# A change to a kernel

A Trainium2 kernel in raw Bass. Each change is traced through the code before it is run; then its result is given, and at the end why.

## The inputs

From the reference program:

~~~python
kernel_name = 'mk_conv_preact_d1_conv_nchw128_846b3b'
_drawn_inputs = setup_inputs
def setup_inputs(seed: int = 0):
    np.random.seed(seed)
    _w = jnp.asarray
    def _rec_inputs():
        import jax
        import jax.numpy as jnp
        _gk = jax.random.key(seed)
        x = -0.0001142 + 0.9999 * jax.random.normal(jax.random.fold_in(_gk, 1), (64, 128, 36, 100), jnp.float32)
        return x
    x = _rec_inputs()
    def _L0_conv_setup():
        import jax, jax.numpy as jnp
        import numpy as np
        B, C, H, W = (64, 128, 36, 100)
        KSZ = 9
        PAD = 4
        key = jax.random.key(seed)
        k1, k2 = jax.random.split(key, 2)
        x = jax.random.normal(k1, (B, C, H, W), dtype=jnp.float32)
        kernel = jax.random.normal(k2, (C, KSZ, 1, C), dtype=jnp.float32) * 0.02
        bias = jnp.zeros((C,), dtype=jnp.float32)
        return {'x': x, 'kernel': kernel, 'bias': bias}
    _L0_conv_all = _L0_conv_setup()
    _L0_conv_in = {k: v for k, v in _L0_conv_all.items() if k in ('kernel', 'bias', )}
    del _L0_conv_all
    return {
        "x": x,
        "L0_conv_kernel": _L0_conv_in["kernel"],
        "L0_conv_bias": _L0_conv_in["bias"],
    }
def setup_inputs(seed=0):
    import zlib
    import numpy as np
    out = dict(_drawn_inputs(seed))
    spreads = {'L0_conv_bias': (0.0, 0.1)}
    factors = {}
    for name, (base, spread) in spreads.items():
        noise = np.random.default_rng([zlib.crc32(name.encode()), seed]).standard_normal(out[name].shape)
        drawn = base * np.exp(spread * noise) if base else spread * noise
        out[name] = jnp.asarray(drawn.astype(out[name].dtype))
    for name, factor in factors.items():
        out[name] = (out[name] * factor).astype(out[name].dtype)
    return out
~~~

## The kernel

This version passes the check below.

~~~python
import concourse.bass as bass
from concourse import mybir
from contextlib import ExitStack
def conv_scan_kernel(nc: bass.Bass, x: bass.AP, taps: bass.AP, bias: bass.AP, out: bass.AP):
    f32 = mybir.dt.float32
    f32r = mybir.dt.float32r
    ALU = mybir.AluOpType
    ACT = mybir.ActivationFunctionType
    IMAGES, C, H, W = x.shape
    TAPS = taps.shape[1]
    PAD = TAPS // 2
    NORM_GROUP = 4
    EPS = 1e-5
    G = 5
    GROUPS = -(-IMAGES // G)
    HALF = H // 2
    CHUNK = HALF // 2
    STATS_ROWS = (3, 3 + G)
    COLS = G * W
    U = W // 2
    PAIRS = TAPS // 2
    Q = W + 2 * PAD
    V = Q // 2
    YOUNG_SLOTS, OLD_SLOTS = 3, 5
    BN = CHUNK * W // 2
    BN_PER_IMAGE = 4 * 2
    EVEN_W, ODD_W, SUM_W, LAST_W = 0, PAIRS, 2 * PAIRS, 3 * PAIRS
    WEIGHTS = 3 * PAIRS + 1
    CHAINS = ("young", "old")
    x_view = x.rearrange("b c h w -> c b (h w)")
    out_view = out.rearrange("b c h w -> c b (h w)")
    def first_image(g):
        return 0 if isinstance(g, int) and g == 0 else g * G - (G * GROUPS - IMAGES)
    ctx = ExitStack()
    with ctx:
        def sb(name, shape, dt=f32):
            return ctx.enter_context(nc.sbuf_tensor(name, shape, dt))
        def sem(name):
            return ctx.enter_context(nc.semaphore(name))
        def pair_of(make, name):
            return {c: make(f"{name}_{c}") for c in CHAINS}
        x_young = sb("x_young", [C, YOUNG_SLOTS, G, CHUNK * W])
        x_old = sb("x_old", [C, OLD_SLOTS, G, CHUNK * W])
        x_ring = {"young": (x_young, YOUNG_SLOTS), "old": (x_old, OLD_SLOTS)}
        w_high = sb("w_high", [C, WEIGHTS, C], f32r)
        w_low = sb("w_low", [C, WEIGHTS, C], f32r)
        bias_col = sb("bias_col", [C, 1])
        y = pair_of(lambda n: sb(n, [C, COLS]), "y")
        shared = pair_of(lambda n: sb(n, [C, G * U]), "shared")
        x_norm = pair_of(lambda n: sb(n, [C, COLS]), "x_norm")
        qd_row = sb("qd_row", [C, 2, G, Q])
        q_row, d_row = qd_row[:, 0, :, :], qd_row[:, 1, :, :]
        high = pair_of(lambda n: sb(n, [C, 2, 2, G, V], f32r), "high")
        low = pair_of(lambda n: sb(n, [C, 2, 2, G, V], f32r), "low")
        group_mean = sb("group_mean", [C, C])
        bn = sb("bn", [C, G, BN_PER_IMAGE * 6])
        mean_var = sb("mean_var", [C, G, 2])
        stat = sb("stat", [C, 6, G])
        norm = pair_of(lambda n: sb(n, [C, 2, G]), "norm")
        y_ps = pair_of(lambda n: ctx.enter_context(nc.psum_tensor(n, [C, 512], f32)), "y_ps")
        sum_ps = pair_of(lambda n: ctx.enter_context(nc.psum_tensor(n, [C, 512], f32)), "sum_ps")
        stat_ps = ctx.enter_context(nc.psum_tensor("stat_ps", [C, 2, G], f32))
        spare = x_young[:, YOUNG_SLOTS - 1, :, :].rearrange("p g n -> p (g n)")
        w_raw = spare[:, 0:TAPS * C].rearrange("p (k o) -> p k o", k=TAPS)
        w_sum = spare[:, TAPS * C:(TAPS + PAIRS) * C].rearrange("p (k o) -> p k o", k=PAIRS)
        weights_loaded = sem("weights_loaded")
        first_loaded = [sem(f"first_loaded{n}") for n in range(4)]
        chunk_loaded = pair_of(sem, "chunk_loaded")
        chunk_stored = pair_of(sem, "chunk_stored")
        mask_cleared = sem("mask_cleared")
        mask_ready = sem("mask_ready")
        pads_cleared = sem("pads_cleared")
        sums_made = sem("sums_made")
        high_made = sem("high_made")
        weights_ready = sem("weights_ready")
        sum_done = pair_of(sem, "sum_done")
        y_done = pair_of(sem, "y_done")
        shared_ready = pair_of(sem, "shared_ready")
        norm_ready = pair_of(sem, "norm_ready")
        y_ready = pair_of(sem, "y_ready")
        q_ready = pair_of(sem, "q_ready")
        d_ready = pair_of(sem, "d_ready")
        high_ready = pair_of(sem, "high_ready")
        low_ready = pair_of(sem, "low_ready")
        row_final = pair_of(sem, "row_final")
        bn_taken = sem("bn_taken")
        stats_step = sem("stats_step")
        newton = sem("newton")
        mean_in = sem("mean_in")
        mean_out = sem("mean_out")
        var_in = sem("var_in")
        var_out = sem("var_out")
        var_eps = sem("var_eps")
        root_ready = sem("root_ready")
        scales_ready = sem("scales_ready")
        block = ctx.enter_context(nc.Block())
        def chunk_of(chain, phase):
            ring, slots = x_ring[chain]
            return (phase if chain == "young" else phase - 2) % slots
        def x_row(chain, slot, r):
            ring, _ = x_ring[chain]
            return ring[:, bass.ds(slot, 1), :, bass.ds(r * W, W)].rearrange("p s g w -> p (s g) w")
        def by_image(a):
            return a[:, :].rearrange("p (g w) -> p g w", g=G)
        S0, V0, VN = PAD - 2, (PAD - 2) // 2, U + 1
        def by_parity(part):
            return qd_row[:, part, :, S0:S0 + 2 * VN].rearrange("p g (v two) -> p two g v", two=2)
        def operand(a, part):
            return a[:, :, part, :, V0:V0 + VN]
        Q_PART, D_PART = -1, 0
        STAT_STEPS = 6
        @block.sync
        def _(sp):
            sp.dma_start(w_raw, taps.rearrange("c k one o -> c k (one o)")).then_inc(weights_loaded, 16)
            sp.dma_start(bias_col[:, :], bias.rearrange("(c one) -> c one", one=1)).then_inc(weights_loaded, 16)
            def load(chain, phase, group, k, done):
                ring, slots = x_ring[chain]
                row = k * CHUNK + (HALF if chain == "old" else 0)
                sp.dma_start(
                    ring[:, bass.ds(phase % slots, 1), :, :].rearrange("p s g n -> p (s g) n"),
                    x_view[:, bass.ds(first_image(group), G), row * W:(row + CHUNK) * W],
                ).then_inc(done, 16)
            for k in range(2):
                load("young", k, 0, k, first_loaded[2 * k])
                load("old", k, 0, k, first_loaded[2 * k + 1])
            def store(chain, phase, group, k):
                ring, slots = x_ring[chain]
                row = k * CHUNK + (HALF if chain == "old" else 0)
                sp.dma_start(
                    out_view[:, bass.ds(first_image(group), G), row * W:(row + CHUNK) * W],
                    ring[:, bass.ds(chunk_of(chain, phase), 1), :, :].rearrange("p s g n -> p (s g) n"),
                ).then_inc(chunk_stored[chain], 16)
            def period(i, young, old, ahead):
                for k in range(2):
                    p = 2 * i + k
                    if ahead:
                        if isinstance(i, int) and p == 0:
                            sp.wait_ge(weights_ready, 1)
                        else:
                            sp.wait_ge(chunk_stored["young"], 16 * p)
                        if not isinstance(i, int) or p > 2:
                            sp.wait_ge(chunk_stored["old"], 16 * (p - 2))
                        load("young", p + 2, i + 1, k, chunk_loaded["young"])
                        load("old", p + 2, i + 1, k, chunk_loaded["old"])
                    if young:
                        sp.wait_ge(row_final["young"], HALF * i + CHUNK * (k + 1))
                        store("young", p, i, k)
                    if old:
                        sp.wait_ge(row_final["old"], HALF * (i - 1) + CHUNK * (k + 1))
                        store("old", p, i - 1, k)
            period(0, True, False, True)
            period(1, True, True, True)
            with sp.Fori(2, GROUPS - 1) as i:
                period(i, True, True, True)
            period(GROUPS - 1, True, True, False)
            period(GROUPS, False, True, False)
            sp.wait_ge(chunk_stored["young"], 16 * 2 * GROUPS)
            sp.wait_ge(chunk_stored["old"], 16 * 2 * GROUPS)
        @block.gpsimd
        def _(pool):
            nc.gpsimd.memset(group_mean[:, :], 1.0 / NORM_GROUP).then_inc(mask_cleared, 1)
            blocks = group_mean[:, :].rearrange("p (a b) -> p a b", b=NORM_GROUP)
            pool.wait_ge(mask_cleared, 1)
            nc.gpsimd.affine_select(out=blocks, in_=blocks, compare_op=ALU.is_ge, fill=0.0, base=0,
                                    pattern=[[-NORM_GROUP, C // NORM_GROUP], [0, NORM_GROUP]],
                                    channel_multiplier=1).then_inc(mask_cleared, 1)
            pool.wait_ge(mask_cleared, 2)
            nc.gpsimd.affine_select(out=blocks, in_=blocks, compare_op=ALU.is_ge, fill=0.0,
                                    base=NORM_GROUP - 1,
                                    pattern=[[NORM_GROUP, C // NORM_GROUP], [0, NORM_GROUP]],
                                    channel_multiplier=-1).then_inc(mask_ready, 1)
        @block.tensor
        def _(pe):
            def products(bank, weight, moving, start=False, stop=False):
                return nc.tensor.matmul(bank, weight, moving, start=start, stop=stop,
                                        skip_group_check=True)
            def row(c, n):
                even, odd = y_ps[c][:, 0:G * U], y_ps[c][:, G * U:COLS]
                both, total = y_ps[c][:, 0:COLS], sum_ps[c][:, 0:G * U]
                def shared_sum(w, moving, start=False, stop=False):
                    for j in range(PAIRS):
                        last = products(total, w[:, SUM_W + j, :], moving[:, 1, 0, :, j:j + U],
                                        start and j == 0, stop and j == PAIRS - 1)
                    return last
                def last_tap(w, moving, start=False):
                    products(both, w[:, LAST_W, :], moving[:, :, 0, :, PAIRS:PAIRS + U], start)
                def differences(w, moving, stop=False):
                    for j in range(PAIRS):
                        products(even, w[:, EVEN_W + j, :], moving[:, 0, 1, :, j:j + U])
                        last = products(odd, w[:, ODD_W + j, :], moving[:, 1, 1, :, j:j + U],
                                        stop=stop and j == PAIRS - 1)
                    return last
                pe.wait_ge(high_ready[c], 2 * n + Q_PART)
                shared_sum(w_high, high[c], start=True)
                last_tap(w_high, high[c], start=True)
                shared_sum(w_low, high[c])
                last_tap(w_low, high[c])
                pe.wait_ge(low_ready[c], 2 * n + Q_PART)
                shared_sum(w_high, low[c], stop=True).then_inc(sum_done[c], 1)
                last_tap(w_high, low[c])
                pe.wait_ge(high_ready[c], 2 * n + D_PART)
                differences(w_high, high[c])
                differences(w_low, high[c])
                pe.wait_ge(low_ready[c], 2 * n + D_PART)
                differences(w_high, low[c], stop=True).then_inc(y_done[c], 1)
            def average_means(g):
                pe.wait_ge(mean_in, g)
                nc.tensor.matmul(stat_ps[:, 0, :], group_mean[:, :], stat[:, 0, :],
                                 start=True, stop=True).then_inc(mean_out, 1)
            def average_variances(g):
                pe.wait_ge(var_in, g)
                nc.tensor.matmul(stat_ps[:, 1, :], group_mean[:, :], stat[:, 1, :],
                                 start=True, stop=True).then_inc(var_out, 1)
            pe.wait_ge(mask_ready, 1)
            average_means(1)
            average_variances(1)
            pe.wait_ge(weights_ready, 1)
            def period(i, young, old, ahead):
                for k in range(2):
                    with pe.Fori(0, CHUNK - 1) as r:
                        plain(i, k, r, young, old)
                    if k == 1 and ahead:
                        average_means(i + 2)
                        if young:
                            row("young", HALF * i + HALF)
                        average_variances(i + 2)
                        if old:
                            row("old", HALF * (i - 1) + HALF)
                    else:
                        plain(i, k, CHUNK - 1, young, old)
            def plain(i, k, r, young, old):
                if young:
                    row("young", HALF * i + CHUNK * k + r + 1)
                if old:
                    row("old", HALF * (i - 1) + CHUNK * k + r + 1)
            period(0, True, False, True)
            with pe.Fori(1, GROUPS - 1) as i:
                period(i, True, True, True)
            period(GROUPS - 1, True, True, False)
            period(GROUPS, False, True, False)
        @block.scalar
        def _(act):
            def normalise(c, slot, r, scales):
                row = x_row(c, slot, r)
                for b in range(G):
                    last = nc.scalar.activation(by_image(x_norm[c])[:, b, :], row[:, b, :], ACT.Identity,
                                                scale=norm[scales][:, 0, b:b + 1],
                                                bias=norm[scales][:, 1, b:b + 1])
                last.then_inc(norm_ready[c], 1)
            def high_parts(c, n):
                for part, ready in enumerate((q_ready, d_ready)):
                    act.wait_ge(ready[c], n)
                    nc.scalar.activation(operand(high[c], part), by_parity(part),
                                         ACT.Copy).then_inc(high_ready[c], 1)
            def share(c, n):
                act.wait_ge(sum_done[c], n)
                nc.scalar.activation(shared[c][:, :], sum_ps[c][:, 0:G * U], ACT.Identity,
                                     bias=bias_col[:, 0:1]).then_inc(shared_ready[c], 1)
            def roots(g):
                act.wait_ge(var_eps, g)
                nc.scalar.activation(stat[:, 3, :], stat[:, 2, :], ACT.Sqrt).then_inc(root_ready, 1)
            roots(1)
            act.wait_ge(weights_loaded, 32)
            act.wait_ge(scales_ready, 1)
            act.wait_ge(pads_cleared, 1)
            normalise("young", 0, 0, "young")
            high_parts("young", 1)
            share("young", 1)
            normalise("young", 0, 1, "young")
            def period(i, young, old, ahead):
                for k in range(2):
                    p = 2 * i + k
                    ny, no = HALF * i + CHUNK * k + 1, HALF * (i - 1) + CHUNK * k + 1
                    def step(r, y_next, o_next):
                        if young:
                            high_parts("young", ny + r + 1)
                            share(*(("old", no + r) if old else ("young", ny + r + 1)))
                            if y_next:
                                normalise("young", *y_next)
                        if old:
                            high_parts("old", no + r + 1)
                            share(*(("young", ny + r + 1) if young else ("old", no + r + 1)))
                        if o_next:
                            normalise("old", *o_next)
                    def rows(slot_phase, r, on, c):
                        return (chunk_of(c, slot_phase), r, c) if on else None
                    with act.Fori(0, CHUNK - 2) as r:
                        step(r, rows(p, r + 2, young, "young"), rows(p, r + 2, old, "old"))
                    if k == 0:
                        for r in (CHUNK - 2, CHUNK - 1):
                            step(r, rows(p + 1, r + 2 - CHUNK, young, "young"),
                                 rows(p + 1, r + 2 - CHUNK, old, "old"))
                        continue
                    r = CHUNK - 2
                    step(r, None, (chunk_of("old", p + 1), 0, "young") if young else None)
                    r = CHUNK - 1
                    if young and ahead:
                        roots(i + 2)
                    if young and old:
                        share("old", no + r)
                    if young:
                        act.wait_ge(scales_ready, i + 2)
                        if ahead:
                            normalise("young", chunk_of("young", p + 1), 0, "young")
                            high_parts("young", ny + r + 1)
                            normalise("young", chunk_of("young", p + 1), 1, "young")
                        high_parts("old", no + r + 1)
                        share(*(("young", ny + r + 1) if ahead else ("old", no + r + 1)))
                        normalise("old", chunk_of("old", p + 1), 1, "old")
            period(0, True, False, True)
            with act.Fori(1, GROUPS - 1) as i:
                period(i, True, True, True)
            period(GROUPS - 1, True, True, False)
            period(GROUPS, False, True, False)
        @block.vector
        def _(dve):
            def clear(a):
                return nc.vector.memset(a, 0.0)
            for c in CHAINS:
                for a in (high[c], low[c]):
                    clear(a[:, :, :, :, :].bitcast(f32))
            clear(qd_row[:, :, :, :]).then_inc(pads_cleared, 1)
            dve.wait_ge(weights_loaded, 32)
            pair = w_raw[:, 0:2 * PAIRS, :].rearrange("p (j two) o -> p two j o", two=2)
            nc.vector.tensor_tensor(w_sum, pair[:, 0, :, :], pair[:, 1, :, :], ALU.add).then_inc(sums_made, 1)
            nc.vector.tensor_copy(w_high[:, EVEN_W:EVEN_W + PAIRS, :], pair[:, 0, :, :])
            nc.vector.tensor_scalar(w_high[:, ODD_W:ODD_W + PAIRS, :], pair[:, 1, :, :], -1.0, None, ALU.mult)
            dve.wait_ge(sums_made, 1)
            nc.vector.tensor_copy(w_high[:, SUM_W:SUM_W + PAIRS, :], w_sum)
            nc.vector.tensor_copy(w_high[:, LAST_W, :], w_raw[:, TAPS - 1, :]).then_inc(high_made, 1)
            dve.wait_ge(high_made, 1)
            def low_weights(at, n, full):
                return nc.vector.tensor_tensor(w_low[:, at:at + n, :], full,
                                               w_high[:, at:at + n, :].bitcast(f32), ALU.subtract)
            low_weights(EVEN_W, PAIRS, pair[:, 0, :, :])
            for j in range(PAIRS):
                nc.vector.scalar_tensor_tensor(w_low[:, ODD_W + j, :], pair[:, 1, j, :], -1.0,
                                               w_high[:, ODD_W + j, :].bitcast(f32), ALU.mult, ALU.subtract)
            low_weights(SUM_W, PAIRS, w_sum)
            low_weights(LAST_W, 1, w_raw[:, TAPS - 1:TAPS, :]).then_inc(weights_ready, 1)
            def bn_chunk(chain, slot, k, b):
                ring, _ = x_ring[chain]
                for half in range(2):
                    at = 6 * (4 * k + 2 * (chain == "old") + half)
                    last = nc.vector.bn_stats(
                        bn[:, bass.ds(b, 1), at:at + 6].rearrange("p b s -> p (b s)"),
                        ring[:, bass.ds(slot, 1), bass.ds(b, 1), half * BN:half * BN + BN]
                        .rearrange("p s b n -> p (s b n)"))
                return last
            def channel_stats(g):
                for b in range(G):
                    last = nc.vector.bn_aggr(mean_var[:, b, :], bn[:, b, :])
                base = STAT_STEPS * (g - 1)
                last.then_inc(stats_step, 1)
                dve.wait_ge(stats_step, base + 1)
                nc.vector.tensor_copy(stat[:, 0, :], mean_var[:, :, 0]).then_inc(mean_in, 1)
            def group_variance(g):
                base = STAT_STEPS * (g - 1)
                dve.wait_ge(mean_out, g)
                nc.vector.tensor_tensor(stat[:, 4, :], mean_var[:, :, 0], stat_ps[:, 0, :],
                                        ALU.subtract).then_inc(stats_step, 1)
                dve.wait_ge(stats_step, base + 2)
                nc.vector.tensor_tensor(stat[:, 5, :], stat[:, 4, :], stat[:, 4, :],
                                        ALU.mult).then_inc(stats_step, 1)
                dve.wait_ge(stats_step, base + 3)
                nc.vector.tensor_tensor(stat[:, 1, :], stat[:, 5, :], mean_var[:, :, 1],
                                        ALU.add).then_inc(var_in, 1)
            def variance_eps(g):
                dve.wait_ge(var_out, g)
                nc.vector.tensor_scalar(stat[:, 2, :], stat_ps[:, 1, :], EPS, None,
                                        ALU.add).then_inc(var_eps, 1)
            def scales(g, keep_old):
                base = STAT_STEPS * (g - 1)
                if keep_old:
                    dve.wait_ge(norm_ready["old"], HALF * (g - 2) + 1)
                    nc.vector.tensor_copy(norm["old"][:, :, :], norm["young"][:, :, :])
                dve.wait_ge(root_ready, g)
                nc.vector.reciprocal(stat[:, 4, :], stat[:, 3, :]).then_inc(stats_step, 1)
                dve.wait_ge(stats_step, base + 4)
                nc.vector.tensor_tensor(stat[:, 5, :], stat[:, 4, :], stat[:, 4, :],
                                        ALU.mult).then_inc(stats_step, 1)
                dve.wait_ge(stats_step, base + 5)
                nc.vector.tensor_tensor(stat[:, 3, :], stat[:, 5, :], stat[:, 2, :],
                                        ALU.mult).then_inc(stats_step, 1)
                dve.wait_ge(stats_step, base + 6)
                nc.vector.tensor_scalar(stat[:, 5, :], stat[:, 3, :], -0.5, 1.5, ALU.mult,
                                        ALU.add).then_inc(newton, 1)
                dve.wait_ge(newton, 2 * g - 1)
                nc.vector.tensor_tensor(norm["young"][:, 0, :], stat[:, 4, :], stat[:, 5, :],
                                        ALU.mult).then_inc(newton, 1)
                dve.wait_ge(newton, 2 * g)
                nc.vector.scalar_tensor_tensor(norm["young"][:, 1, :], stat_ps[:, 0, :], -1.0,
                                               norm["young"][:, 0, :], ALU.mult, ALU.mult).then_inc(scales_ready, 1)
            def finish_y(c, n):
                dve.wait_ge(shared_ready[c], n)
                dve.wait_ge(y_done[c], n)
                nc.vector.tensor_tensor(
                    y[c][:, :].rearrange("p (u two) -> p two u", two=2),
                    y_ps[c][:, 0:COLS].rearrange("p (two u) -> p two u", two=2),
                    shared[c][:, None, :].to_broadcast([C, 2, G * U]),
                    ALU.add).then_inc(y_ready[c], 1)
                dve.wait_ge(y_ready[c], n)
            def final(c, slot, r, n):
                row = x_row(c, slot, r)
                nc.vector.scalar_tensor_tensor(row, by_image(y[c]), 0.0, row, ALU.max,
                                               ALU.add).then_inc(row_final[c], 1)
            def next_input(c, carry, n, before, result=None, meanwhile=None):
                if before:
                    dve.wait_ge(low_ready[before[0]], 2 * before[1] + D_PART)
                dve.wait_ge(norm_ready[c], n)
                interior = q_row[:, :, PAD:PAD + W]
                if carry is None:
                    nc.vector.tensor_copy(interior, by_image(x_norm[c])).then_inc(q_ready[c], 1)
                else:
                    nc.vector.scalar_tensor_tensor(interior, by_image(y[carry]), 0.0, by_image(x_norm[c]),
                                                   ALU.max, ALU.add).then_inc(q_ready[c], 1)
                if meanwhile:
                    meanwhile()
                dve.wait_ge(q_ready[c], n)
                nc.vector.tensor_tensor(d_row[:, :, S0:PAD + W], q_row[:, :, S0:PAD + W],
                                        q_row[:, :, S0 + 1:PAD + W + 1], ALU.subtract).then_inc(d_ready[c], 1)
                if result:
                    final(c, *result)
                for part, count in enumerate((Q_PART, D_PART)):
                    dve.wait_ge(high_ready[c], 2 * n + count)
                    nc.vector.tensor_tensor(operand(low[c], part), by_parity(part),
                                            operand(high[c], part).bitcast(f32),
                                            ALU.subtract).then_inc(low_ready[c], 1)
                    if result and part == 0:
                        dve.wait_ge(row_final[c], result[2])
            for k in range(2):
                for n, chain in enumerate(CHAINS):
                    dve.wait_ge(first_loaded[2 * k + n], 16)
                    with dve.Fori(0, G) as b:
                        last = bn_chunk(chain, k, k, b)
                        if n == 1:
                            last.then_inc(bn_taken, 1)
            dve.wait_ge(bn_taken, 2 * G)
            channel_stats(1)
            group_variance(1)
            variance_eps(1)
            scales(1, False)
            dve.wait_ge(pads_cleared, 1)
            next_input("young", None, 1, None)
            def period(i, young, old, ahead):
                for k in range(2):
                    p = 2 * i + k
                    ny, no = HALF * i + CHUNK * k + 1, HALF * (i - 1) + CHUNK * k + 1
                    def step(r, stats=False, last_stats=False):
                        b = r - STATS_ROWS[0]
                        def bn_of(chain):
                            dve.wait_ge(chunk_loaded[chain], 16 * (p + 1))
                            ring, slots = x_ring[chain]
                            bn_chunk(chain, (p + 2) % slots, k, b)
                        def bn_of_all():
                            for chain in CHAINS:
                                bn_of(chain)
                        if young:
                            n = ny + r
                            finish_y("young", n)
                            next_input("young", "young", n + 1, ("old", no + r) if old else ("young", n),
                                       (chunk_of("young", p), r, n),
                                       None if not stats else bn_of_all if last_stats or not old
                                       else lambda: bn_of("young"))
                        if last_stats:
                            channel_stats(i + 2)
                        if old:
                            n = no + r
                            finish_y("old", n)
                            next_input("old", "old", n + 1, ("young", ny + r + 1) if young else ("old", n),
                                       (chunk_of("old", p), r, n),
                                       (lambda: bn_of("old")) if stats and not last_stats else None)
                        if last_stats:
                            group_variance(i + 2)
                    if ahead:
                        with dve.Fori(0, STATS_ROWS[0]) as r:
                            step(r)
                        with dve.Fori(STATS_ROWS[0], STATS_ROWS[1] - k) as r:
                            step(r, True)
                        if k == 1:
                            step(STATS_ROWS[1] - 1, True, True)
                    else:
                        with dve.Fori(0, CHUNK - 1) as r:
                            step(r)
                    r = CHUNK - 1
                    if k == 0:
                        step(r)
                        continue
                    ny, no = ny + r, no + r
                    before = ("old", no) if old else ("young", ny)
                    if young:
                        if ahead:
                            variance_eps(i + 2)
                            finish_y("young", ny)
                            scales(i + 2, True)
                            final("young", chunk_of("young", p), r, ny)
                            next_input("young", None, ny + 1, before)
                            before = ("young", ny + 1)
                        else:
                            finish_y("young", ny)
                            dve.wait_ge(norm_ready["old"], HALF * i + 1)
                            nc.vector.tensor_copy(norm["old"][:, :, :],
                                                  norm["young"][:, :, :]).then_inc(scales_ready, 1)
                            final("young", chunk_of("young", p), r, ny)
                        dve.wait_ge(row_final["young"], ny)
                    if old:
                        finish_y("old", no)
                        final("old", chunk_of("old", p), r, no)
                    if young:
                        next_input("old", "young", no + 1, before)
                    if old:
                        dve.wait_ge(row_final["old"], no)
            period(0, True, False, True)
            with dve.Fori(1, GROUPS - 1) as i:
                period(i, True, True, True)
            period(GROUPS - 1, True, True, False)
            period(GROUPS, False, True, False)
def kernel(x, L0_conv_kernel, L0_conv_bias):
    import numpy as np
    import concourse.bacc as bacc
    from concourse import mybir
    from concourse.bass_utils import run_bass_kernel_spmd
    nc = bacc.Bacc("TRN2", target_bir_lowering=False, num_devices=1)
    arrays, args = {}, []
    for name, a in (("x", x), ("taps", L0_conv_kernel), ("bias", L0_conv_bias)):
        a = np.ascontiguousarray(a)
        arrays[f"in_{name}"] = a
        args.append(nc.dram_tensor(f"in_{name}", a.shape, mybir.dt.from_np(a.dtype), kind="ExternalInput").ap())
    out = nc.dram_tensor("out", arrays["in_x"].shape, mybir.dt.float32, kind="ExternalOutput").ap()
    conv_scan_kernel(nc, *args, out)
    r = run_bass_kernel_spmd(nc, [arrays], core_ids=[0])
    return r.results[0]["out"]
~~~

## The check

Each version is built for the chip and then run in the instruction-level simulator with its race detector on. The run must end, and the outputs must be finite and agree with the reference within bounds. A version can fail by a data race, a semaphore race, a deadlock, NaN or inf, wrong values, a read of memory that it has not written, or a refusal by the build. The simulator fills memory that was never written with NaN and refuses most reads of bytes that still belong to an earlier tile.

## Change 1, to the kernel above

~~~diff
--- before.py
+++ after.py
@@ -15,12 +15,13 @@
     GROUPS = -(-IMAGES // G)
     HALF = H // 2
     CHUNK = HALF // 2
-    STATS_ROWS = (3, 3 + G)
+    STATS_ROWS = (2, 2 + G)
     COLS = G * W
     U = W // 2
     PAIRS = TAPS // 2
     Q = W + 2 * PAD
     V = Q // 2
+    STORED_ROWS = ((0, 6), (6, 9))
     YOUNG_SLOTS, OLD_SLOTS = 3, 5
     BN = CHUNK * W // 2
     BN_PER_IMAGE = 4 * 2
@@ -57,6 +58,7 @@
         mean_var = sb("mean_var", [C, G, 2])
         stat = sb("stat", [C, 6, G])
         norm = pair_of(lambda n: sb(n, [C, 2, G]), "norm")
+        norm_next = sb("norm_next", [C, 2, G])
         y_ps = pair_of(lambda n: ctx.enter_context(nc.psum_tensor(n, [C, 512], f32)), "y_ps")
         sum_ps = pair_of(lambda n: ctx.enter_context(nc.psum_tensor(n, [C, 512], f32)), "sum_ps")
         stat_ps = ctx.enter_context(nc.psum_tensor("stat_ps", [C, 2, G], f32))
@@ -85,7 +87,7 @@
         row_final = pair_of(sem, "row_final")
         bn_taken = sem("bn_taken")
         stats_step = sem("stats_step")
-        newton = sem("newton")
+        scales_kept = sem("scales_kept")
         mean_in = sem("mean_in")
         mean_out = sem("mean_out")
         var_in = sem("var_in")
@@ -108,7 +110,7 @@
         def operand(a, part):
             return a[:, :, part, :, V0:V0 + VN]
         Q_PART, D_PART = -1, 0
-        STAT_STEPS = 6
+        STAT_STEPS = 9
         @block.sync
         def _(sp):
             sp.dma_start(w_raw, taps.rearrange("c k one o -> c k (one o)")).then_inc(weights_loaded, 16)
@@ -123,12 +125,14 @@
             for k in range(2):
                 load("young", k, 0, k, first_loaded[2 * k])
                 load("old", k, 0, k, first_loaded[2 * k + 1])
-            def store(chain, phase, group, k):
+            STORED = 16 * len(STORED_ROWS)
+            def store(chain, phase, group, k, first, end):
                 ring, slots = x_ring[chain]
                 row = k * CHUNK + (HALF if chain == "old" else 0)
                 sp.dma_start(
-                    out_view[:, bass.ds(first_image(group), G), row * W:(row + CHUNK) * W],
-                    ring[:, bass.ds(chunk_of(chain, phase), 1), :, :].rearrange("p s g n -> p (s g) n"),
+                    out_view[:, bass.ds(first_image(group), G), (row + first) * W:(row + end) * W],
+                    ring[:, bass.ds(chunk_of(chain, phase), 1), :, first * W:end * W]
+                    .rearrange("p s g n -> p (s g) n"),
                 ).then_inc(chunk_stored[chain], 16)
             def period(i, young, old, ahead):
                 for k in range(2):
@@ -137,25 +141,26 @@
                         if isinstance(i, int) and p == 0:
                             sp.wait_ge(weights_ready, 1)
                         else:
-                            sp.wait_ge(chunk_stored["young"], 16 * p)
+                            sp.wait_ge(chunk_stored["young"], STORED * p)
                         if not isinstance(i, int) or p > 2:
-                            sp.wait_ge(chunk_stored["old"], 16 * (p - 2))
+                            sp.wait_ge(chunk_stored["old"], STORED * (p - 2))
                         load("young", p + 2, i + 1, k, chunk_loaded["young"])
                         load("old", p + 2, i + 1, k, chunk_loaded["old"])
-                    if young:
-                        sp.wait_ge(row_final["young"], HALF * i + CHUNK * (k + 1))
-                        store("young", p, i, k)
-                    if old:
-                        sp.wait_ge(row_final["old"], HALF * (i - 1) + CHUNK * (k + 1))
-                        store("old", p, i - 1, k)
+                    for first, end in STORED_ROWS:
+                        if young:
+                            sp.wait_ge(row_final["young"], 1 + HALF * i + CHUNK * k + end)
+                            store("young", p, i, k, first, end)
+                        if old:
+                            sp.wait_ge(row_final["old"], 1 + HALF * (i - 1) + CHUNK * k + end)
+                            store("old", p, i - 1, k, first, end)
             period(0, True, False, True)
             period(1, True, True, True)
             with sp.Fori(2, GROUPS - 1) as i:
                 period(i, True, True, True)
             period(GROUPS - 1, True, True, False)
             period(GROUPS, False, True, False)
-            sp.wait_ge(chunk_stored["young"], 16 * 2 * GROUPS)
-            sp.wait_ge(chunk_stored["old"], 16 * 2 * GROUPS)
+            sp.wait_ge(chunk_stored["young"], STORED * 2 * GROUPS)
+            sp.wait_ge(chunk_stored["old"], STORED * 2 * GROUPS)
         @block.gpsimd
         def _(pool):
             nc.gpsimd.memset(group_mean[:, :], 1.0 / NORM_GROUP).then_inc(mask_cleared, 1)
@@ -174,7 +179,7 @@
             def products(bank, weight, moving, start=False, stop=False):
                 return nc.tensor.matmul(bank, weight, moving, start=start, stop=stop,
                                         skip_group_check=True)
-            def row(c, n):
+            def row(c, n, meanwhile=None):
                 even, odd = y_ps[c][:, 0:G * U], y_ps[c][:, G * U:COLS]
                 both, total = y_ps[c][:, 0:COLS], sum_ps[c][:, 0:G * U]
                 def shared_sum(w, moving, start=False, stop=False):
@@ -198,6 +203,8 @@
                 pe.wait_ge(low_ready[c], 2 * n + Q_PART)
                 shared_sum(w_high, low[c], stop=True).then_inc(sum_done[c], 1)
                 last_tap(w_high, low[c])
+                if meanwhile:
+                    meanwhile()
                 pe.wait_ge(high_ready[c], 2 * n + D_PART)
                 differences(w_high, high[c])
                 differences(w_low, high[c])
@@ -221,9 +228,7 @@
                         plain(i, k, r, young, old)
                     if k == 1 and ahead:
                         average_means(i + 2)
-                        if young:
-                            row("young", HALF * i + HALF)
-                        average_variances(i + 2)
+                        row("young", HALF * i + HALF, lambda: average_variances(i + 2))
                         if old:
                             row("old", HALF * (i - 1) + HALF)
                     else:
@@ -271,12 +276,14 @@
                 for k in range(2):
                     p = 2 * i + k
                     ny, no = HALF * i + CHUNK * k + 1, HALF * (i - 1) + CHUNK * k + 1
-                    def step(r, y_next, o_next):
+                    def step(r, y_next, o_next, last_stats=False):
                         if young:
                             high_parts("young", ny + r + 1)
                             share(*(("old", no + r) if old else ("young", ny + r + 1)))
                             if y_next:
                                 normalise("young", *y_next)
+                        if last_stats:
+                            roots(i + 2)
                         if old:
                             high_parts("old", no + r + 1)
                             share(*(("young", ny + r + 1) if young else ("old", no + r + 1)))
@@ -292,10 +299,8 @@
                                  rows(p + 1, r + 2 - CHUNK, old, "old"))
                         continue
                     r = CHUNK - 2
-                    step(r, None, (chunk_of("old", p + 1), 0, "young") if young else None)
+                    step(r, None, (chunk_of("old", p + 1), 0, "young") if young else None, ahead)
                     r = CHUNK - 1
-                    if young and ahead:
-                        roots(i + 2)
                     if young and old:
                         share("old", no + r)
                     if young:
@@ -317,6 +322,7 @@
             def clear(a):
                 return nc.vector.memset(a, 0.0)
             for c in CHAINS:
+                clear(y[c][:, :]).then_inc(row_final[c], 1)
                 for a in (high[c], low[c]):
                     clear(a[:, :, :, :, :].bitcast(f32))
             clear(qd_row[:, :, :, :]).then_inc(pads_cleared, 1)
@@ -369,11 +375,8 @@
                 dve.wait_ge(var_out, g)
                 nc.vector.tensor_scalar(stat[:, 2, :], stat_ps[:, 1, :], EPS, None,
                                         ALU.add).then_inc(var_eps, 1)
-            def scales(g, keep_old):
+            def scales(g):
                 base = STAT_STEPS * (g - 1)
-                if keep_old:
-                    dve.wait_ge(norm_ready["old"], HALF * (g - 2) + 1)
-                    nc.vector.tensor_copy(norm["old"][:, :, :], norm["young"][:, :, :])
                 dve.wait_ge(root_ready, g)
                 nc.vector.reciprocal(stat[:, 4, :], stat[:, 3, :]).then_inc(stats_step, 1)
                 dve.wait_ge(stats_step, base + 4)
@@ -384,14 +387,26 @@
                                         ALU.mult).then_inc(stats_step, 1)
                 dve.wait_ge(stats_step, base + 6)
                 nc.vector.tensor_scalar(stat[:, 5, :], stat[:, 3, :], -0.5, 1.5, ALU.mult,
-                                        ALU.add).then_inc(newton, 1)
-                dve.wait_ge(newton, 2 * g - 1)
-                nc.vector.tensor_tensor(norm["young"][:, 0, :], stat[:, 4, :], stat[:, 5, :],
-                                        ALU.mult).then_inc(newton, 1)
-                dve.wait_ge(newton, 2 * g)
-                nc.vector.scalar_tensor_tensor(norm["young"][:, 1, :], stat_ps[:, 0, :], -1.0,
-                                               norm["young"][:, 0, :], ALU.mult, ALU.mult).then_inc(scales_ready, 1)
+                                        ALU.add).then_inc(stats_step, 1)
+                dve.wait_ge(stats_step, base + 7)
+                nc.vector.tensor_tensor(norm_next[:, 0, :], stat[:, 4, :], stat[:, 5, :],
+                                        ALU.mult).then_inc(stats_step, 1)
+                dve.wait_ge(stats_step, base + 8)
+                nc.vector.scalar_tensor_tensor(norm_next[:, 1, :], stat_ps[:, 0, :], -1.0,
+                                               norm_next[:, 0, :], ALU.mult, ALU.mult).then_inc(stats_step, 1)
+            def hand_scales(g, ahead):
+                if g > 1:
+                    dve.wait_ge(norm_ready["old"], HALF * (g - 2) + 1)
+                    last = nc.vector.tensor_copy(norm["old"][:, :, :], norm["young"][:, :, :])
+                    if ahead:
+                        last.then_inc(scales_kept, 1)
+                        dve.wait_ge(scales_kept, g - 1)
+                if ahead:
+                    dve.wait_ge(stats_step, STAT_STEPS * g)
+                    last = nc.vector.tensor_copy(norm["young"][:, :, :], norm_next[:, :, :])
+                last.then_inc(scales_ready, 1)
             def finish_y(c, n):
+                dve.wait_ge(row_final[c], n)
                 dve.wait_ge(shared_ready[c], n)
                 dve.wait_ge(y_done[c], n)
                 nc.vector.tensor_tensor(
@@ -404,9 +419,17 @@
                 row = x_row(c, slot, r)
                 nc.vector.scalar_tensor_tensor(row, by_image(y[c]), 0.0, row, ALU.max,
                                                ALU.add).then_inc(row_final[c], 1)
-            def next_input(c, carry, n, before, result=None, meanwhile=None):
+            def low_part(c, n, part, count):
+                dve.wait_ge(high_ready[c], 2 * n + count)
+                nc.vector.tensor_tensor(operand(low[c], part), by_parity(part),
+                                        operand(high[c], part).bitcast(f32),
+                                        ALU.subtract).then_inc(low_ready[c], 1)
+            def next_input(c, carry, n, before, alone, result=None, meanwhile=None):
+                user = before or ((c, n - 1) if result else None)
                 if before:
-                    dve.wait_ge(low_ready[before[0]], 2 * before[1] + D_PART)
+                    low_part(*before, 1, D_PART)
+                if user:
+                    dve.wait_ge(low_ready[user[0]], 2 * user[1] + Q_PART)
                 dve.wait_ge(norm_ready[c], n)
                 interior = q_row[:, :, PAD:PAD + W]
                 if carry is None:
@@ -414,20 +437,22 @@
                 else:
                     nc.vector.scalar_tensor_tensor(interior, by_image(y[carry]), 0.0, by_image(x_norm[c]),
                                                    ALU.max, ALU.add).then_inc(q_ready[c], 1)
-                if meanwhile:
+                if meanwhile and not alone:
                     meanwhile()
                 dve.wait_ge(q_ready[c], n)
+                if user:
+                    dve.wait_ge(low_ready[user[0]], 2 * user[1] + D_PART)
                 nc.vector.tensor_tensor(d_row[:, :, S0:PAD + W], q_row[:, :, S0:PAD + W],
                                         q_row[:, :, S0 + 1:PAD + W + 1], ALU.subtract).then_inc(d_ready[c], 1)
-                if result:
+                if result and not alone:
                     final(c, *result)
-                for part, count in enumerate((Q_PART, D_PART)):
-                    dve.wait_ge(high_ready[c], 2 * n + count)
-                    nc.vector.tensor_tensor(operand(low[c], part), by_parity(part),
-                                            operand(high[c], part).bitcast(f32),
-                                            ALU.subtract).then_inc(low_ready[c], 1)
-                    if result and part == 0:
-                        dve.wait_ge(row_final[c], result[2])
+                low_part(c, n, 0, Q_PART)
+                if alone:
+                    low_part(c, n, 1, D_PART)
+                    if result:
+                        final(c, *result)
+                    if meanwhile:
+                        meanwhile()
             for k in range(2):
                 for n, chain in enumerate(CHAINS):
                     dve.wait_ge(first_loaded[2 * k + n], 16)
@@ -439,9 +464,10 @@
             channel_stats(1)
             group_variance(1)
             variance_eps(1)
-            scales(1, False)
+            scales(1)
+            hand_scales(1, True)
             dve.wait_ge(pads_cleared, 1)
-            next_input("young", None, 1, None)
+            next_input("young", None, 1, None, True)
             def period(i, young, old, ahead):
                 for k in range(2):
                     p = 2 * i + k
@@ -458,27 +484,29 @@
                         if young:
                             n = ny + r
                             finish_y("young", n)
-                            next_input("young", "young", n + 1, ("old", no + r) if old else ("young", n),
+                            next_input("young", "young", n + 1, ("old", no + r) if old else None, not old,
                                        (chunk_of("young", p), r, n),
-                                       None if not stats else bn_of_all if last_stats or not old
-                                       else lambda: bn_of("young"))
+                                       None if not stats else (lambda: bn_of("young")) if old else bn_of_all)
                         if last_stats:
                             channel_stats(i + 2)
+                            group_variance(i + 2)
+                            if not old:
+                                variance_eps(i + 2)
                         if old:
                             n = no + r
                             finish_y("old", n)
-                            next_input("old", "old", n + 1, ("young", ny + r + 1) if young else ("old", n),
+                            next_input("old", "old", n + 1, ("young", ny + r + 1) if young else None, not young,
                                        (chunk_of("old", p), r, n),
-                                       (lambda: bn_of("old")) if stats and not last_stats else None)
+                                       (lambda: bn_of("old")) if stats else
+                                       (lambda: variance_eps(i + 2)) if last_stats else None)
                         if last_stats:
-                            group_variance(i + 2)
+                            scales(i + 2)
                     if ahead:
                         with dve.Fori(0, STATS_ROWS[0]) as r:
                             step(r)
-                        with dve.Fori(STATS_ROWS[0], STATS_ROWS[1] - k) as r:
+                        with dve.Fori(*STATS_ROWS) as r:
                             step(r, True)
-                        if k == 1:
-                            step(STATS_ROWS[1] - 1, True, True)
+                        step(CHUNK - 2, False, k == 1)
                     else:
                         with dve.Fori(0, CHUNK - 1) as r:
                             step(r)
@@ -487,29 +515,22 @@
                         step(r)
                         continue
                     ny, no = ny + r, no + r
-                    before = ("old", no) if old else ("young", ny)
+                    owed = ("old", no) if old else None
                     if young:
+                        hand_scales(i + 2, ahead)
+                        finish_y("young", ny)
+                        final("young", chunk_of("young", p), r, ny)
                         if ahead:
-                            variance_eps(i + 2)
-                            finish_y("young", ny)
-                            scales(i + 2, True)
-                            final("young", chunk_of("young", p), r, ny)
-                            next_input("young", None, ny + 1, before)
-                            before = ("young", ny + 1)
+                            next_input("young", None, ny + 1, owed, False)
+                            owed = ("young", ny + 1)
                         else:
-                            finish_y("young", ny)
-                            dve.wait_ge(norm_ready["old"], HALF * i + 1)
-                            nc.vector.tensor_copy(norm["old"][:, :, :],
-                                                  norm["young"][:, :, :]).then_inc(scales_ready, 1)
-                            final("young", chunk_of("young", p), r, ny)
-                        dve.wait_ge(row_final["young"], ny)
+                            low_part(*owed, 1, D_PART)
+                            owed = None
                     if old:
                         finish_y("old", no)
                         final("old", chunk_of("old", p), r, no)
                     if young:
-                        next_input("old", "young", no + 1, before)
-                    if old:
-                        dve.wait_ge(row_final["old"], no)
+                        next_input("old", "young", no + 1, owed, not ahead)
             period(0, True, False, True)
             with dve.Fori(1, GROUPS - 1) as i:
                 period(i, True, True, True)
~~~

### Trace

1. Hunks in order.
- `STATS_ROWS` becomes (2, 7); `STORED_ROWS` is new.
- `norm_next` [C,2,G] is new SBUF. Semaphore `newton` is replaced by `scales_kept`, and `STAT_STEPS` becomes 9.
- SP: each chunk is stored in two pieces, with `STORED` = 32 and `row_final` thresholds raised by 1.
- PE: `average_variances` moves inside the young row.
- ACT: `roots` moves into step r = 7.
- DVE: `y` is cleared with a `row_final` increment. `scales` writes `norm_next`, and `hand_scales` copies it.
- DVE: `finish_y` gains a wait. `low_part` is split out, so the D part of one chain is issued in the other chain's `next_input`.
- DVE: the period schedule and its tail are rewritten.

2. Space: `norm_next` adds 40 bytes per partition. The rings take 8·5·900·4 = 144000 bytes, the weights 13312, and everything else about 33 KB. The total is near 191 KB, under the 208 KiB usable. The semaphore count does not change.

3. Is `row_final` counted consistently? `clear(y[c][:, :])` gives 1, and `final` of row n brings it to n+1. SP waits for `1 + HALF*i + CHUNK*k + end`. For i=0, k=0, end=6 that is 7, reached by row 6. For k=1, end=9 it is 19, reached by row 18. `finish_y(c, n)` waits for n, meaning final n-1 (or the clear) has landed before `y` is overwritten. Final n-1 is always issued earlier, so this wait cannot block itself.

4. Stores against loads. At phase p exactly 2p young stores have been issued, and the wait is 32p, the full count. Old stores start at phase 2, so 2(p-2) have been issued and the wait is 32(p-2). No later DMA can fill either count. Young slot (p+2)%3 last held phase p-1, which is stored. Old slot (p+2)%5 held phase p-3, processed in phase p-1 and stored. Image 4 is written by groups 0 and 1: phase 2's young store follows the wait for 64, and phase 4's old store follows the wait for 64. The two pieces touch disjoint columns, and 2·26 stores give the closing 832.

5. Does `bn_of` wait on an ambiguous load? At rows 2..6 of phase p it waits for 16(p+1). Load p+3 needs chunk p fully final, which comes after row 8, so only p+1 loads exist. b runs 0..4 for both k, so all 48 statistics per image are filled before row 7's `channel_stats`.

6. Statistics steps: the increments are channel 1, subtract 2, square 3, reciprocal 4, then 5, 6, 7, 8, 9. `hand_scales` waits for `STAT_STEPS * g`, which matches. `stat_ps[:, 0, :]` is read by the ninth step; the next `average_means` needs a later `mean_in`, behind that wait.

7. Deadlock at r=7, k=1 with both chains.
- DVE finishes young 17. `next_input` young 18 issues `low_part` old 17 D, then Q of young 18, then `channel_stats` gives `mean_in`.
- PE needs only old 17 D before `average_means`, so `mean_out` comes and `group_variance` gives `var_in`.
- PE does the Q products of young 18 and then `average_variances`.
- ACT does high young 18 and share old 17, then waits in `roots`. DVE's `finish_y` old 17 has its share.
- `low_part` young 18 D has its high part, and `norm_ready` old 18 came at r=6. `variance_eps` therefore runs and frees `roots`; only afterwards does DVE need high old 18 Q. No cycle.

8. Period 0, r=7: `alone` makes both low parts, then the statistics, `variance_eps` and `scales` follow. ACT needs share young 18, whose sum PE produces before `average_variances`. It advances.

9. `hand_scales(i+2)`: `norm_ready["old"]` ≥ 18i+1 comes from ACT's r=7 normalise of the next old row with young scales. By then all readers of both `norm` tables have completed: young 18 was awaited in `next_input`. The `scales_kept` wait for g-1 sits between the read and the overwrite of `norm["young"]`. `scales_ready` reaches 1 at start, 13 after period 11 and 14 in period 12, where ACT waits for i+2 = 14.

10. `q_row` and `d_row` reuse. With `before`, the D `low_part` waits for `high_ready`, which implies `d_ready`, so the subtraction has finished reading `q_row`. `low_ready` Q is awaited before `q_row` is overwritten, and D before `d_row` is. The Trainium skill warns that DVE program order alone does not make a dependent access safe, so calls with `user` None need care.
- Period 0 tail, young 19: nothing direct is awaited. `finish_y("young", 18)` waits for `y_done` 18, and PE raised that after `low_ready` 36. Closed transitively.
- Period 12 tail, old: `finish_y("old", no)` gives the same chain through `low_part(*owed, 1, D_PART)`.

11. Does every D part get made exactly once? Young 19 is made by the old 1 call, and old 1 by young 20's call in period 1. In period 12's tail, old no is made by the explicit `low_part`, and old no+1 by `alone`. Period 13 is all `alone`, so its last `finish_y` has its D part. Counts 2n-1 and 2n stay in order within each chain.

12. PSUM reuse: PE starts row n+1 only after `high_ready`, which follows `q_ready` n+1, after the `y_ready` n wait. For `sum_ps`, ACT shares n before high n+1, also in the tail: share old 18 precedes high old 19. `low[c]` is rewritten only after `y_done`. No same-bank pair is left unordered.

13. Build: `if g > 1` in `hand_scales` is evaluated with g = i + 2 from a `Fori` value. Runtime comparisons such as `rv < n` produce condition objects; a truthy one selects the required branch. The printed lines do not show how its truth value behaves, and the older code guards with `isinstance`. This remains a modest risk of a build refusal.

14. Weighing: no ordering or counting fault emerged. The riskiest access is the `q_row` overwrite with `user` None, closed by `dve.wait_ge(y_done[c], n)`. The forecast is a pass, with the comparison in step 13 as the main residue.

Verdict before the run: it passes the check (chance of passing: 82 in 100).

### Result

The version passed the check.

## Why change 1 passed

A near version deadlocked:

~~~text
DeadlockException: Deadlock detected!
simulate(): machine quiescent with 32 timeline(s) still parked — deadlock:
  core 0 I-1376: parked on SemWait { wait: SyncWait { sync_type: semaphore, id: 132, ant_name: Some("low_ready_old"), wait_mode: sem_ge_imm, wait_value: Some(432), wait_reg: None }, receive_overhead_ns: 29 }
  core 0 I-2637: parked on SemWait { wait: SyncWait { sync_type: semaphore, id: 126, ant_name: Some("q_ready_old"), wait_mode: sem_ge_imm, wait_value: Some(217), wait_reg: None }, receive_overhead_ns: 8 }
[cut]
~~~

From that version to this one (the hunks that bear on the fault; 7 others are left out):

~~~diff
--- before.py
+++ after.py
@@ -523,5 +524,7 @@
                             next_input("young", None, ny + 1, owed, False)
                             owed = ("young", ny + 1)
-                        dve.wait_ge(row_final["young"], ny)
+                        else:
+                            low_part(*owed, 1, D_PART)
+                            owed = None
                     if old:
                         finish_y("old", no)
~~~

The easiest place to break is the young branch of the last row of period 12, where `ahead` is false. There `owed = ("old", no)`, with `no` = 18·11 + 9 + 1 + 8 = 216, and the D part of old row 216 has not been made. PE raises `y_done` for that row only after `pe.wait_ge(low_ready[c], 2 * n + D_PART)`, that is 432. DVE's `finish_y("old", no)` waits for that `y_done`. The added `low_part(*owed, 1, D_PART)` in the `else` supplies the increment first, and `owed = None` keeps it from being made twice.

The near version had no such branch. It left the D part to `next_input("old", "young", no + 1, owed, not ahead)`, which DVE issues after `finish_y("old", no)`. The message fits. I-1376 is parked on `low_ready_old` at 432, which is PE's wait. I-2637 is parked on `q_ready_old` at 217, which is ACT's `high_parts("old", no + r + 1)`, row 217. DVE's own park is likely in the cut part.

The periods with `ahead` true escape, because `next_input("young", None, ny + 1, owed, False)` makes the owed part before `finish_y("old", no)`. The rule comes from the code: an increment queued behind a wait that depends on it never comes.

The trace in hindsight. The forecast was right. Step 11 decided it: "In period 12's tail, old no is made by the explicit `low_part`". It counted the part and placed it, but did not say that its absence would park PE at 432. Step 14 ranked another access, the `q_row` overwrite, as riskiest; its closing through `y_done` holds. The recounts agree: 190668 bytes of SBUF, nine statistics increments, closing store count 832, `scales_ready` 14 in period 12. Step 13 rested on a guess about the truth value of `g > 1` for a loop value; the result settles that it builds and gives accepted values. The chip was not run.

To carry over. When a change defers a part of one chain's work into the other chain's next call, check each special last period: the deferred increment must be issued before the same engine waits on anything that needs it.
